# Adjacency and mirror transposes split into two 64-row halves, with row pairs sharing two PSUM banks

A Trainium2 kernel in raw Bass, reviewed for correctness before it was run.

## The reference

~~~python
import numpy as np
import jax
import jax.numpy as jnp
def _softmax(x, axis=-1):
    return jax.nn.softmax(x, axis=axis)
def _gelu(x):
    return jax.nn.gelu(x, approximate=True)
def _silu(x):
    return jax.nn.silu(x)
def _sigmoid(x):
    return jax.nn.sigmoid(x)
def _layernorm(x, axis=-1, eps=1e-05):
    m = jnp.mean(x, axis=axis, keepdims=True)
    v = jnp.var(x, axis=axis, keepdims=True)
    return (x - m) / jnp.sqrt(v + eps)
def _scatter_add(tgt, idx, src, axis=0):
    return tgt.at[idx].add(src)
def _segment_sum(src, seg, n):
    return jax.ops.segment_sum(src, seg, n)
kernel_name = 'mk_adj_resnorm_d1_adj_r2_8ff179'
def setup_inputs(seed: int=0):
    np.random.seed(seed)
    _w = jnp.asarray
    def _rec_inputs():
        import jax
        import jax.numpy as jnp
        _gk = jax.random.key(seed)
        x = -0.000929 + 1 * jax.random.normal(jax.random.fold_in(_gk, 1), (8, 2048, 64), jnp.float32)
        _w = (1.0 + jnp.arange(2048, dtype=jnp.float32)) ** (-0.5)
        _w = _w / _w.mean()
        _pij = jnp.clip(0.00390625 * _w[:, None] * _w[None, :], 0.0, 1.0)
        _a = jax.random.uniform(jax.random.fold_in(_gk, 2), (8, 2048, 2048)) < _pij
        _a = jnp.logical_or(_a, jnp.eye(2048, dtype=bool))
        _af = _a.astype(jnp.float32)
        _af = _af * jax.random.uniform(jax.random.fold_in(_gk, 3), (8, 2048, 2048), jnp.float32, 0.05, 1)
        adj = _af
        return (x, adj)
    x, adj = _rec_inputs()
    def _L0_gnn_setup():
        import jax, jax.numpy as jnp
        import numpy as np
        B, N, C, R = (4, 2048, 64, 16)
        EPS = 1e-12
        key = jax.random.key(seed)
        k_x, k_w, k_u = jax.random.split(key, 3)
        x = jax.random.normal(k_x, (B, N, C), dtype=jnp.float32)
        W = jax.random.uniform(k_w, (B, N, N), dtype=jnp.float32)
        U = 0.01 * jax.random.normal(k_u, (N, R), dtype=jnp.float32)
        w_scale = jnp.asarray(1.0, dtype=jnp.float32)
        return {'x': x, 'W': W, 'U': U, 'w_scale': w_scale}
    _L0_gnn_all = _L0_gnn_setup()
    _L0_gnn_in = {k: v for k, v in _L0_gnn_all.items() if k in ('U', 'w_scale')}
    del _L0_gnn_all
    return {'x': x, 'adj': adj, 'L0_gnn_U': _L0_gnn_in['U'], 'L0_gnn_w_scale': _L0_gnn_in['w_scale']}
def reference(x, adj, L0_gnn_U, L0_gnn_w_scale):
    import jax
    import jax.numpy as jnp
    def _L0_gnn_ref(x, W, U, w_scale):
        import jax, jax.numpy as jnp
        import numpy as np
        B, N, C, R = (4, 2048, 64, 16)
        EPS = 1e-12
        Ws = 0.5 * (W + jnp.swapaxes(W, -1, -2))
        A = jax.nn.sigmoid(U @ U.T)
        K = Ws * A[None, :, :]
        deg = jnp.maximum(K.sum(axis=-1), EPS)
        d = jax.lax.rsqrt(deg)
        K = K * d[:, :, None] * d[:, None, :]
        return w_scale * jnp.einsum('bnm,bmc->bnc', K, x)
    x = _layernorm(x + _L0_gnn_ref(x, adj, L0_gnn_U, L0_gnn_w_scale), axis=-1)
    return x
_drawn_inputs = setup_inputs
def setup_inputs(seed=0):
    import zlib
    import numpy as np
    out = dict(_drawn_inputs(seed))
    spreads = {}
    factors = {'L0_gnn_U': 64.0}
    for name, (base, spread) in spreads.items():
        noise = np.random.default_rng([zlib.crc32(name.encode()), seed]).standard_normal(out[name].shape)
        drawn = base * np.exp(spread * noise) if base else spread * noise
        out[name] = jnp.asarray(drawn.astype(out[name].dtype))
    for name, factor in factors.items():
        out[name] = (out[name] * factor).astype(out[name].dtype)
    return out
~~~

## The kernel before

This version passed the check below.

~~~python
from contextlib import ExitStack
import numpy as np
import concourse.bass as bass
from concourse import mybir
ALU = mybir.AluOpType
ACT = mybir.ActivationFunctionType
F32 = mybir.dt.float32
F32R = mybir.dt.float32r
AX_X = mybir.AxisListType.X
P = 128
G = 4
UW = G * P
DEG_EPS = 1e-12
LN_EPS = 1e-5
STEPS = [(0, 0), (1, 0), (1, 1), (2, 0), (3, 0), (2, 1), (3, 1), (3, 2), (2, 2), (3, 3)]
FIRST_LOADS = [u for i, j in STEPS for u in (((j, i), (i, j)) if i != j else ((i, j),))]
Z_GROUPS = [(0, G, 4), (G, 2 * G, 6), (2 * G, 3 * G, 8), (3 * G, 4 * G, 9)]
NZ = len(Z_GROUPS)
PAIRS = [((0, 0), (0, 1)), ((0, 2), (0, 3)), ((1, 0), (1, 1)), ((1, 2), (1, 3)),
         ((2, 0), (2, 1)), ((3, 0), (3, 1)), ((2, 2), (2, 3)), ((3, 2), (3, 3))]
PAIR_OF = {u: q for q, pair in enumerate(PAIRS) for u in pair}
Z_OF_PAIR = {0: 0, 2: 1, 4: 2, 5: 3}
LAST_PAIR_OF_Z = [1, 3, 6, 7]
LAST_PAIR_OF_BANK = [5, 7]
LOADS = [(0, 1), (0, 0)] + [u for pair in PAIRS[1:] for u in pair]
def lower_width(step, r):
    i, j = STEPS[step]
    return UW if i != j else P * (r + 1)
def upper_rows(step):
    return G if STEPS[step][0] != STEPS[step][1] else G - 1
LOWER = [(s, r) for s in range(len(STEPS)) for r in range(G)]
UPPER = [(s, r) for s in range(len(STEPS)) for r in range(upper_rows(s))]
NL, NU, NQ = len(LOWER), len(UPPER), len(PAIRS)
TW_RING, KT_RING = 4, 2
UPPERS_TO = [sum(upper_rows(t) for t in range(s + 1)) for s in range(len(STEPS))]
A_AT = [sum(lower_width(*g) for g in LOWER[:n]) for n in range(NL + 1)]
UPPER_LAG = 2
PRODUCT_ROWS = [29, 29, 31, 31, 37, 37, 37, 37, 41, 41, 41, 41, 45, 45, 45, 45, 45, 45, 48, 48, 48, 48, 48, 48, 53, 53, 57, 57, 62, 62, 62, 64]
DEG_ROWS = [25, 34, 40, 43]
Z_ROWS = [26, 37, 43, 45]
KEEP_ROW = 61
SCALE_ROW = 51
COPY_ROWS = [58, 65]
Y_ROWS = [64, 67]
Y_SCALE_ROWS = [64, 67]
ADD_ROWS = [71, 72, 73, 74]
MEAN_ROW = 76
CENTER_ROWS = [76, 77, 78, 79]
SQUARE_ROW = 80
VAR_ROW = 82
DIVIDE_ROWS = [86, 87, 88, 89]
STORE_PAIR = 6
LN_PARTS = 4
X_AFTER = 9
GATES = 3
OWN = sum(row < NL for row in PRODUCT_ROWS[G - 1::G])
def upper_row_of(s, r):
    return (s + 1) * G + r + UPPER_LAG
def gates_before(row):
    return min(NL, 1 + GATES * row // 2) if row else 0
def due(row, lag, clock):
    return clock == NL * lag + row
LAST_PAIRS = [n for n in PAIRS[OWN:] if n[0][1] == 0] + [n for n in PAIRS[OWN:] if n[0][1] != 0]
LAST_BANK0 = sum(n[0][1] == 0 for n in PAIRS[OWN:])
LAST_Y_CHUNK = 2
def kernel_body(nc, x, adj, u, w_scale, out):
    B, N, C = x.shape
    R = u.shape[1]
    NC = N // P
    NU_SIDE = N // UW
    assert N == NU_SIDE * UW and 2 * C == P and 4 * R <= P and NU_SIDE == 4
    with ExitStack() as ctx:
        def sb(name, shape, dt=F32, scope=ctx):
            return scope.enter_context(nc.sbuf_tensor(name, shape, dt))
        def sem(name):
            return ctx.enter_context(nc.semaphore(name))
        with ExitStack() as early:
            ut_a = sb("ut_a", [P, N], F32R, early)
            ut_b = sb("ut_b", [P, N], F32R, early)
            stack_a = sb("stack_a", [P, NC, P], F32, early)
            stack_b = sb("stack_b", [P, NC, P], F32, early)
        place = [(2, 2), (3, 3), (3, 2), (2, 3)]
        place += [n for n in FIRST_LOADS if n not in place]
        K = {n: sb(f"k_{n[0]}{n[1]}", [P, G, UW]) for n in place}
        A = sb("gate", [P, A_AT[NL]])
        xt = sb("xt", [P, NC, C])
        x_keep = sb("x_keep", [P, NC, C])
        z = sb("z", [P, NC, C])
        h = sb("h", [P, NC, C])
        y_sb = sb("y_sb", [P, 2, UW])
        ident = sb("ident", [P, P])
        deg_parts = sb("deg_parts", [P, NC, 5])
        deg = sb("deg", [P, NC])
        d = sb("d", [P, NC])
        f = sb("f", [P, NC])
        minus_half = sb("minus_half", [P, NC])
        mean = sb("mean", [P, NC])
        var = sb("var", [P, NC])
        rstd = sb("rstd", [P, NC])
        ws = sb("ws", [P, 1])
        u_sb = h[:, :, :].rearrange("p n c -> p (n c)")[:, 0:NC * R].rearrange("p (n r) -> p n r", n=NC)
        tw = ctx.enter_context(nc.psum_tensor("tw", [P, TW_RING, UW], F32))
        kt = ctx.enter_context(nc.psum_tensor("kt", [P, KT_RING, UW], F32))
        yp = ctx.enter_context(nc.psum_tensor("yp", [P, 2, UW], F32))
        tw_bank = [g % TW_RING for g in range(NL)]
        assert NL % TW_RING == 0 and NU % KT_RING == 0
        def h_last(k):
            return K[(1, 0)][:, k, :].rearrange("p (n c) -> p n c", c=C)
        loaded = {n: sem(f"loaded_{n[0]}{n[1]}") for n in LOADS}
        h_moved, ws_loaded, x_loaded = sem("h_moved"), sem("ws_loaded"), sem("x_loaded")
        x_kept = sem("x_kept")
        const_ready, ident_ready = sem("const_ready"), sem("ident_ready")
        high_ready, stack_ready = sem("high_ready"), sem("stack_ready")
        ut_done, ut_copied = sem("ut_done"), sem("ut_copied")
        uu_done, gate_ready = sem("uu_done"), sem("gate_ready")
        tw_done, sum_done, lower_done = sem("tw_done"), sem("sum_done"), sem("lower_done")
        kt_done, upper_done = sem("kt_done"), sem("upper_done")
        deg_summed, deg_ready, d_ready, z_ready = sem("deg_summed"), sem("deg_ready"), sem("d_ready"), sem("z_ready")
        prod_done, y_copied, yt_done = sem("prod_done"), sem("y_copied"), sem("yt_done")
        f_ready, y_scaled, h_ready = sem("f_ready"), sem("y_scaled"), sem("h_ready")
        h_summed, mean_ready, centered, squared = sem("h_summed"), sem("mean_ready"), sem("centered"), sem("squared")
        sq_summed, var_ready, rstd_ready, normed = sem("sq_summed"), sem("var_ready"), sem("rstd_ready"), sem("normed")
        UT_BANKS = [(yp, 0), (yp, 1), (tw, 0), (tw, 1), (tw, 2), (tw, 3), (kt, 0), (kt, 1)]
        first_unit = {m: min(q for q, pair in enumerate(PAIRS) for n in pair if n[1] == m) for m in range(NU_SIDE)}
        last_unit = {m: max(q for q, pair in enumerate(PAIRS) for n in pair if n[1] == m) for m in range(NU_SIDE)}
        def rows_of(t, b):
            return t[b, :, :].rearrange("(n p) c -> p n c", p=P)
        def per_row(v, n0, n1):
            return v[:, n0:n1].unsqueeze(2).broadcast_to([P, n1 - n0, C])
        block = ctx.enter_context(nc.Block())
        @block.sync
        def _(sp):
            def load_unit(b, n):
                i, j = n
                src = adj[b, i * UW:(i + 1) * UW, j * UW:(j + 1) * UW].rearrange("(g p) m -> p g m", p=P)
                sp.dma_start(K[n][:, :, :], src).then_inc(loaded[n], 16)
            sp.dma_start(u_sb, u.rearrange("(n p) r -> p n r", p=P)).then_inc(h_moved, 16)
            for k, n in enumerate(FIRST_LOADS):
                if k == X_AFTER:
                    sp.dma_start(xt[:, :, :], rows_of(x, 0)).then_inc(x_loaded, 16)
                if n in ((3, 2), (2, 3)):
                    sp.wait_ge(ut_done, 8)
                if n in ((2, 2), (3, 3)):
                    sp.wait_ge(uu_done, NL)
                load_unit(0, n)
            def load_pair(b, q):
                sp.wait_ge(prod_done, b * NQ + (q + 1 - NQ))
                for n in (LOADS[0:2] if q == 0 else PAIRS[q]):
                    load_unit(b, n)
            def store(b):
                sp.wait_ge(normed, LN_PARTS * (b + 1))
                sp.dma_start(rows_of(out, b), h[:, :, :]).then_inc(h_moved, 16)
            for q in range(NQ):
                load_pair(1, q)
            with sp.Fori(2, B) as b:
                for q in range(NQ):
                    load_pair(b, q)
                    if q == STORE_PAIR:
                        store(b - 2)
            store(B - 2)
            for k in range(2):
                sp.wait_ge(normed, LN_PARTS * (B - 1) + (k + 1))
                sp.dma_start(rows_of(out, B - 1)[:, 8 * k:8 * k + 8, :], h_last(k)).then_inc(h_moved, 16)
            sp.wait_ge(h_moved, 16 * (B + 2))
        @block.gpsimd
        def _(pool):
            nc.gpsimd.memset(ident[:, :], 0.0).then_inc(const_ready, 1)
            pool.wait_ge(const_ready, 1)
            nc.gpsimd.affine_select(out=ident[:, :], in_=ident[:, :], compare_op=ALU.not_equal, fill=1.0,
                                    base=0, pattern=[[-1, P]], channel_multiplier=1).then_inc(ident_ready, 1)
            nc.gpsimd.memset(minus_half[:, :], -0.5).then_inc(const_ready, 1)
            pool.wait_ge(const_ready, 2)
            def part(k):
                return slice(k * NC // LN_PARTS, (k + 1) * NC // LN_PARTS)
            def add_x(b, k):
                if k == 0:
                    pool.wait_ge(x_kept, b + 1)
                pool.wait_ge(y_scaled, 2 * b + (2 * k // LN_PARTS + 1))
                nc.gpsimd.tensor_tensor(h[:, part(k), :], h[:, part(k), :], x_keep[:, part(k), :],
                                        ALU.add).then_inc(h_ready, 1)
            def center(b, k):
                if k == 0:
                    pool.wait_ge(mean_ready, b + 1)
                nc.gpsimd.tensor_tensor(h[:, part(k), :], h[:, part(k), :],
                                        per_row(mean, part(k).start, part(k).stop),
                                        ALU.add).then_inc(centered, 1)
            def spread(b):
                pool.wait_ge(var_ready, b + 1)
                nc.gpsimd.tensor_tensor(rstd[:, :], var[:, :], minus_half[:, :], ALU.pow).then_inc(rstd_ready, 1)
            def divide(b, k):
                if k == 0:
                    pool.wait_ge(rstd_ready, b + 1)
                nc.gpsimd.tensor_tensor(h[:, part(k), :], h[:, part(k), :],
                                        per_row(rstd, part(k).start, part(k).stop),
                                        ALU.mult).then_inc(normed, 1)
            def degrees(b, k):
                pool.wait_ge(deg_ready, NZ * b + (k + 1))
                s = slice(*Z_GROUPS[k][:2])
                nc.gpsimd.tensor_tensor(d[:, s], deg[:, s], minus_half[:, s], ALU.pow).then_inc(d_ready, 1)
            def beside_row(b, row):
                pool.wait_ge(lower_done, b * NL + row)
            def beside(b, row, lag):
                for k in range(NZ):
                    if due(row, lag, DEG_ROWS[k]):
                        degrees(b, k)
                for k in range(LN_PARTS):
                    if due(row, lag, ADD_ROWS[k]):
                        beside_row(b + lag, row)
                        add_x(b, k)
                    if due(row, lag, CENTER_ROWS[k]):
                        beside_row(b + lag, row)
                        center(b, k)
                    if due(row, lag, DIVIDE_ROWS[k]):
                        beside_row(b + lag, row)
                        divide(b, k)
                if due(row, lag, VAR_ROW):
                    spread(b)
            def steps(b, lags):
                for row in range(NL):
                    for lag in range(lags - 1, -1, -1):
                        beside(b - lag, row, lag)
            steps(0, 1)
            steps(1, 2)
            with pool.Fori(2, B) as b:
                steps(b, 3)
            for k in range(NZ):
                if DEG_ROWS[k] >= NL:
                    degrees(B - 1, k)
            for k in range(LN_PARTS):
                if ADD_ROWS[k] >= 2 * NL:
                    add_x(B - 2, k)
            for k in range(LN_PARTS):
                if CENTER_ROWS[k] >= 2 * NL:
                    center(B - 2, k)
            if VAR_ROW >= 2 * NL:
                spread(B - 2)
            for k in range(LN_PARTS):
                if DIVIDE_ROWS[k] >= 2 * NL:
                    divide(B - 2, k)
            pool.wait_ge(normed, LN_PARTS * (B - 1))
            for k in range(2):
                pool.wait_ge(var_ready, B - 1 + (k + 1))
                s = slice(8 * k, 8 * k + 8)
                nc.gpsimd.tensor_tensor(rstd[:, s], var[:, s], minus_half[:, s], ALU.pow).then_inc(rstd_ready, 1)
        @block.tensor
        def _(pe):
            def bank_free(b, g, first):
                before = [n for n in range(g) if tw_bank[n] == tw_bank[g]]
                if before:
                    pe.wait_ge(sum_done, b * NL + (before[-1] + 1))
                elif not first:
                    last = max(n for n in range(NL) if tw_bank[n] == tw_bank[g])
                    pe.wait_ge(sum_done, b * NL + (last + 1 - NL))
            def transpose_adjacency(b, s, r, first):
                i, j = STEPS[s]
                g = s * G + r
                if r == 0:
                    pe.wait_ge(loaded[(j, i)], b * 16 + 16)
                bank_free(b, g, first)
                for c in range(lower_width(s, r) // P):
                    t = pe.transpose(tw[:, tw_bank[g], c * P:(c + 1) * P], K[(j, i)][:, c, r * P:(r + 1) * P],
                                     ident[:, :])
                t.then_inc(tw_done, 1)
            def transpose_rows(b, s, r, first):
                i, j = STEPS[s]
                g = UPPER.index((s, r))
                if r == 0:
                    pe.wait_ge(lower_done, b * NL + G * (s + 1))
                if not first or g >= KT_RING:
                    pe.wait_ge(upper_done, b * NU + (g + 1 - KT_RING))
                chunks = range(G) if i != j else range(r + 1, G)
                for k, c in enumerate(chunks):
                    t = pe.transpose(kt[:, g % KT_RING, k * P:(k + 1) * P], K[(i, j)][:, c, r * P:(r + 1) * P],
                                     ident[:, :])
                t.then_inc(kt_done, 1)
            def product(b, q, c, first):
                if c == 0:
                    if q in Z_OF_PAIR:
                        pe.wait_ge(z_ready, NZ * b + (Z_OF_PAIR[q] + 1))
                    if q == 0 and first:
                        pe.wait_ge(gate_ready, NL)
                    elif q < 2 and not first:
                        pe.wait_ge(y_scaled, 2 * b + (q - 1))
                for n, m in PAIRS[q]:
                    at = (m % 2) * C
                    t = pe.matmul(yp[at:at + C, m // 2, :], z[:, n * G + c, :], K[(n, m)][:, c, :],
                                  start=(q == first_unit[m] and c == 0), stop=(q == last_unit[m] and c == G - 1))
                if c == G - 1:
                    t.then_inc(prod_done, 1)
            def transpose_last_y(k):
                pe.wait_ge(y_copied, 2 * B - 2 + (k + 1))
                if k == 0:
                    pe.wait_ge(sum_done, B * NL)
                for c in range(G):
                    t = pe.transpose(tw[:, k, c * P:(c + 1) * P], K[(0, 0)][:, k, c * P:(c + 1) * P],
                                     ident[:, :])
                t.then_inc(yt_done, 1)
            def transpose_y(b, k):
                pe.wait_ge(y_copied, 2 * b + (k + 1))
                for c in range(G):
                    t = pe.transpose(yp[:, k, c * P:(c + 1) * P], y_sb[:, k, c * P:(c + 1) * P], ident[:, :])
                t.then_inc(yt_done, 1)
            def outer_product(g):
                s, r = LOWER[g]
                i, j = STEPS[s]
                if g >= 2:
                    pe.wait_ge(gate_ready, g - 1)
                w = lower_width(s, r)
                pe.matmul(yp[:, g % 2, 0:w], ut_a[:, (i * G + r) * P:(i * G + r + 1) * P],
                          ut_b[:, j * UW:j * UW + w], start=True, stop=True).then_inc(uu_done, 1)
            def products_at(b, row, lag, first):
                for at in range(NQ * G):
                    if due(row, lag, PRODUCT_ROWS[at]):
                        product(b, at // G, at % G, first)
            def uppers_at(b, row, lag, first):
                for up in UPPER:
                    if due(row, lag, upper_row_of(*up)):
                        transpose_rows(b, *up, first)
            def steps(b, lags):
                for row in range(NL):
                    transpose_adjacency(b, *LOWER[row], lags == 1)
                    for lag in range(lags):
                        for k in range(2):
                            if due(row, lag, Y_ROWS[k]):
                                transpose_y(b - lag, k)
                    if lags == 1:
                        for g in range(gates_before(row), gates_before(row + 1)):
                            outer_product(g)
                    for lag in range(lags - 1, -1, -1):
                        products_at(b - lag, row, lag, lags - lag == 1)
                    for lag in range(lags - 1, -1, -1):
                        uppers_at(b - lag, row, lag, lags - lag == 1)
            pe.wait_ge(ident_ready, 1)
            for k, (dst, bank) in enumerate(UT_BANKS):
                if k < 2:
                    pe.wait_ge(stack_ready, k + 1)
                src = (stack_a, stack_b)[k % 2]
                for n in range(G):
                    t = pe.transpose(dst[:, bank, n * P:(n + 1) * P], src[:, G * (k // 2) + n, :], ident[:, :])
                t.then_inc(ut_done, 1)
            pe.wait_ge(ut_copied, 8)
            steps(0, 1)
            steps(1, 2)
            with pe.Fori(2, B) as b:
                steps(b, 3)
            for row in range(NL):
                uppers_at(B - 1, row, 1, False)
            for q, pair in enumerate(LAST_PAIRS):
                if pair in PAIRS and PAIRS.index(pair) in Z_OF_PAIR:
                    pe.wait_ge(z_ready, NZ * (B - 1) + (Z_OF_PAIR[PAIRS.index(pair)] + 1))
                for c in range(G):
                    if q == LAST_BANK0 and c == LAST_Y_CHUNK:
                        transpose_last_y(0)
                    for n, m in pair:
                        at = (m % 2) * C
                        t = pe.matmul(yp[at:at + C, m // 2, :], z[:, n * G + c, :], K[(n, m)][:, c, :],
                                      start=False, stop=(q in (LAST_BANK0 - 1, NQ - OWN - 1) and c == G - 1))
                t.then_inc(prod_done, 1)
            transpose_last_y(1)
        @block.scalar
        def _(act):
            def gate_row(g):
                w = lower_width(*LOWER[g])
                act.wait_ge(uu_done, g + 1)
                nc.scalar.activation(A[:, A_AT[g]:A_AT[g] + w], yp[:, g % 2, 0:w],
                                     ACT.Sigmoid).then_inc(gate_ready, 1)
            def upper_row(b, s, r):
                i, j = STEPS[s]
                g = UPPER.index((s, r))
                c0, part = (0, i) if i != j else (P * (r + 1), 4)
                n = j * G + r
                act.wait_ge(kt_done, b * NU + (g + 1))
                nc.scalar.activation(K[(j, i)][:, r, c0:UW], kt[:, g % KT_RING, 0:UW - c0], ACT.Copy,
                                     accum_out=deg_parts[:, n, part:part + 1]).then_inc(upper_done, 1)
            def copy_y(b, k, first):
                act.wait_ge(prod_done, b * NQ + (LAST_PAIR_OF_BANK[k] + 1))
                if not first:
                    act.wait_ge(sq_summed, b)
                nc.scalar.activation(y_sb[:, k, :], yp[:, k, :], ACT.Copy).then_inc(y_copied, 1)
            def square(b):
                act.wait_ge(centered, LN_PARTS * (b + 1))
                nc.scalar.activation(y_sb[:, :, :].rearrange("p k w -> p (k w)"),
                                     h[:, :, :].rearrange("p n c -> p (n c)"), ACT.Square).then_inc(squared, 1)
            def keep_x(b, first):
                act.wait_ge(x_loaded, b * 16 + 16)
                if not first:
                    act.wait_ge(h_ready, LN_PARTS * b)
                nc.scalar.activation(x_keep[:, :, :].rearrange("p n c -> p (n c)"),
                                     xt[:, :, :].rearrange("p n c -> p (n c)"), ACT.Copy).then_inc(x_kept, 1)
            def load_x(b):
                act.dma_start(xt[:, :, :], rows_of(x, b)).then_inc(x_loaded, 16)
            def uppers_at(b, row, lag):
                for up in UPPER:
                    if due(row, lag, upper_row_of(*up)):
                        upper_row(b, *up)
            def beside(b, row, lag, first):
                if due(row, lag, KEEP_ROW):
                    keep_x(b, first)
                    act.wait_ge(z_ready, NZ * (b + 1))
                    act.wait_ge(x_kept, b + 1)
                    load_x(b + 1)
                for k in range(2):
                    if due(row, lag, COPY_ROWS[k]):
                        copy_y(b, k, first)
                if due(row, lag, SQUARE_ROW):
                    square(b)
            def steps(b, lags):
                for row in range(NL):
                    if lags == 1:
                        for g in range(gates_before(row), gates_before(row + 1)):
                            gate_row(g)
                    for lag in range(lags - 1, -1, -1):
                        uppers_at(b - lag, row, lag)
                    for lag in range(lags - 1, -1, -1):
                        beside(b - lag, row, lag, lags - lag == 1)
            act.dma_start(ws[:, :], w_scale.partition_broadcast(P)).then_inc(ws_loaded, 16)
            for k in range(4):
                act.wait_ge(ut_done, 2 * k + 2)
                src, bank = UT_BANKS[2 * k + 1]
                nc.scalar.activation(ut_b[:, k * UW:(k + 1) * UW], src[:, bank, :], ACT.Copy).then_inc(ut_copied, 1)
            steps(0, 1)
            steps(1, 2)
            with act.Fori(2, B) as b:
                steps(b, 3)
            for row in range(NL):
                uppers_at(B - 1, row, 1)
            if SQUARE_ROW >= 2 * NL:
                square(B - 2)
            for k in range(2):
                act.wait_ge(prod_done, B * NQ - (len(LAST_PAIRS) - LAST_BANK0 if k == 0 else 0))
                nc.scalar.activation(K[(0, 0)][:, k, :], yp[:, k, :], ACT.Copy).then_inc(y_copied, 1)
                act.wait_ge(centered, LN_PARTS * (B - 1) + (k + 1))
                nc.scalar.activation(K[(0, 1)][:, k, :], K[(1, 0)][:, k, :], ACT.Square).then_inc(squared, 1)
        @block.vector
        def _(dve):
            def add_row(b, g):
                s, r = LOWER[g]
                w = lower_width(s, r)
                row = K[STEPS[s]][:, r, 0:w]
                if r == 0:
                    dve.wait_ge(loaded[STEPS[s]], b * 16 + 16)
                dve.wait_ge(tw_done, b * NL + (g + 1))
                nc.vector.tensor_tensor(row, tw[:, tw_bank[g], 0:w], row, ALU.add).then_inc(sum_done, 1)
            def gate_product(b, g, first):
                s, r = LOWER[g]
                i, j = STEPS[s]
                w = lower_width(s, r)
                row = K[(i, j)][:, r, 0:w]
                if first:
                    dve.wait_ge(gate_ready, g + 1)
                dve.wait_ge(sum_done, b * NL + (g + 1))
                nc.vector.tensor_tensor_reduce(row, row, A[:, A_AT[g]:A_AT[g] + w], 1.0, 0.0, ALU.mult, ALU.add,
                                               deg_parts[:, i * G + r, j:j + 1]).then_inc(lower_done, 1)
            def sum_degrees(b, k):
                n0, n1, top = Z_GROUPS[k]
                dve.wait_ge(lower_done, b * NL + G * (top + 1))
                dve.wait_ge(upper_done, b * NU + UPPERS_TO[top])
                nc.vector.tensor_reduce(deg[:, n0:n1], deg_parts[:, n0:n1, :], AX_X, ALU.add).then_inc(deg_summed, 1)
                dve.wait_ge(deg_summed, NZ * b + (k + 1))
                nc.vector.tensor_scalar(deg[:, n0:n1], deg[:, n0:n1], 0.5, DEG_EPS, ALU.mult,
                                        ALU.max).then_inc(deg_ready, 1)
            def make_z(b, k, first):
                n0, n1, _ = Z_GROUPS[k]
                dve.wait_ge(d_ready, NZ * b + (k + 1))
                dve.wait_ge(x_loaded, b * 16 + 16)
                if not first:
                    dve.wait_ge(prod_done, b * NQ + (LAST_PAIR_OF_Z[k] + 1 - NQ))
                nc.vector.tensor_tensor(z[:, n0:n1, :], xt[:, n0:n1, :], per_row(d, n0, n1),
                                        ALU.mult).then_inc(z_ready, 1)
            def scale(b):
                dve.wait_ge(d_ready, NZ * b + NZ)
                nc.vector.tensor_scalar(f[:, :], d[:, :], ws[:, 0:1], 0.5, ALU.mult, ALU.mult).then_inc(f_ready, 1)
            def scale_y(b, k):
                if k == 0:
                    dve.wait_ge(f_ready, b + 1)
                    dve.wait_ge(h_moved, b * 16 + 16)
                dve.wait_ge(yt_done, 2 * b + (k + 1))
                src = yp[:, k, :].rearrange("p (c half e) -> p half c e", c=G, half=2)
                fk = f[:, 8 * k:8 * k + 8].rearrange("p (half c) -> p half c", half=2).unsqueeze(3)
                dst = h[:, 8 * k:8 * k + 8, :].rearrange("p (half c) e -> p half c e", half=2)
                nc.vector.tensor_tensor(dst, src, fk.broadcast_to([P, 2, G, C]),
                                        ALU.mult).then_inc(y_scaled, 1)
            def row_mean(b):
                dve.wait_ge(h_ready, LN_PARTS * (b + 1))
                nc.vector.tensor_reduce(mean[:, :], h[:, :, :], AX_X, ALU.add).then_inc(h_summed, 1)
                dve.wait_ge(h_summed, b + 1)
                nc.vector.tensor_scalar(mean[:, :], mean[:, :], -1.0 / C, None, ALU.mult).then_inc(mean_ready, 1)
            def row_var(b):
                dve.wait_ge(squared, b + 1)
                nc.vector.tensor_reduce(var[:, :], y_sb[:, :, :].rearrange("p k (n c) -> p (k n) c", c=C), AX_X,
                                        ALU.add).then_inc(sq_summed, 1)
                dve.wait_ge(sq_summed, b + 1)
                nc.vector.tensor_scalar(var[:, :], var[:, :], 1.0 / C, LN_EPS, ALU.mult,
                                        ALU.add).then_inc(var_ready, 1)
            def beside(b, row, lag, first):
                for k in range(2):
                    if due(row, lag, Y_SCALE_ROWS[k]):
                        scale_y(b, k)
                if due(row, lag, MEAN_ROW):
                    row_mean(b)
                if due(row, lag, VAR_ROW):
                    row_var(b)
                for k in range(NZ):
                    if due(row, lag, DEG_ROWS[k]):
                        sum_degrees(b, k)
                    if due(row, lag, Z_ROWS[k]):
                        make_z(b, k, first)
                if due(row, lag, SCALE_ROW):
                    scale(b)
            def steps(b, lags):
                for g in range(NL):
                    add_row(b, g)
                    if g:
                        gate_product(b, g - 1, lags == 1)
                    elif lags > 1:
                        gate_product(b - 1, NL - 1, lags == 2)
                    for lag in range(lags - 1, -1, -1):
                        beside(b - lag, g, lag, lags - lag == 1)
            def finish_last(k):
                s, hk, done = slice(8 * k, 8 * k + 8), h_last(k), B - 1 + (k + 1)
                parts_done = LN_PARTS * (B - 1) + (k + 1)
                dve.wait_ge(yt_done, 2 * B - 2 + (k + 1))
                src = tw[:, k, :].rearrange("p (c half e) -> p half c e", c=G, half=2)
                fk = f[:, s].rearrange("p (half c) -> p half c", half=2).unsqueeze(3)
                nc.vector.tensor_tensor(hk.rearrange("p (half c) e -> p half c e", half=2), src,
                                        fk.broadcast_to([P, 2, G, C]), ALU.mult).then_inc(y_scaled, 1)
                dve.wait_ge(y_scaled, 2 * B - 2 + (k + 1))
                nc.vector.tensor_tensor(hk, hk, xt[:, s, :], ALU.add).then_inc(h_ready, 1)
                dve.wait_ge(h_ready, parts_done)
                if k == 0:
                    dve.wait_ge(centered, LN_PARTS * (B - 1))
                nc.vector.tensor_reduce(mean[:, s], hk, AX_X, ALU.add).then_inc(h_summed, 1)
                dve.wait_ge(h_summed, done)
                nc.vector.tensor_scalar(mean[:, s], mean[:, s], -1.0 / C, None, ALU.mult).then_inc(mean_ready, 1)
                dve.wait_ge(mean_ready, done)
                nc.vector.tensor_tensor(hk, hk, per_row(mean, 8 * k, 8 * k + 8), ALU.add).then_inc(centered, 1)
                dve.wait_ge(squared, done)
                if k == 0:
                    dve.wait_ge(rstd_ready, B - 1)
                nc.vector.tensor_reduce(var[:, s], K[(0, 1)][:, k, :].rearrange("p (n c) -> p n c", c=C), AX_X,
                                        ALU.add).then_inc(sq_summed, 1)
                dve.wait_ge(sq_summed, done)
                nc.vector.tensor_scalar(var[:, s], var[:, s], 1.0 / C, LN_EPS, ALU.mult,
                                        ALU.add).then_inc(var_ready, 1)
                dve.wait_ge(rstd_ready, done)
                nc.vector.tensor_tensor(hk, hk, per_row(rstd, 8 * k, 8 * k + 8), ALU.mult).then_inc(normed, 1)
            nc.vector.memset(deg_parts[:, :, :], 0.0)
            nc.vector.memset(stack_a[:, :, 4 * R:P], 0.0)
            nc.vector.memset(stack_b[:, :, 4 * R:P], 0.0)
            dve.wait_ge(h_moved, 16)
            for part, t in ((0, stack_a), (2, stack_a), (0, stack_b), (1, stack_b)):
                last = nc.vector.tensor_copy(t[:, :, part * R:(part + 1) * R].bitcast(F32R), u_sb)
            last.then_inc(high_ready, 1)
            dve.wait_ge(high_ready, 1)
            high = stack_a[:, :, 0:R]
            for t, parts in ((stack_a, (1, 3)), (stack_b, (2, 3))):
                for part in parts:
                    last = nc.vector.tensor_tensor(t[:, :, part * R:(part + 1) * R], u_sb, high, ALU.subtract)
                last.then_inc(stack_ready, 1)
            for k in range(4):
                dve.wait_ge(ut_done, 2 * k + 1)
                src, bank = UT_BANKS[2 * k]
                nc.vector.tensor_copy(ut_a[:, k * UW:(k + 1) * UW], src[:, bank, :]).then_inc(ut_copied, 1)
            dve.wait_ge(ws_loaded, 16)
            steps(0, 1)
            steps(1, 2)
            with dve.Fori(2, B) as b:
                steps(b, 3)
            gate_product(B - 1, NL - 1, False)
            for k in range(NZ):
                if DEG_ROWS[k] >= NL:
                    sum_degrees(B - 1, k)
                if Z_ROWS[k] >= NL:
                    make_z(B - 1, k, False)
            for k in range(2):
                if Y_SCALE_ROWS[k] >= 2 * NL:
                    scale_y(B - 2, k)
            if MEAN_ROW >= 2 * NL:
                row_mean(B - 2)
            if VAR_ROW >= 2 * NL:
                row_var(B - 2)
            scale(B - 1)
            dve.wait_ge(f_ready, B)
            for k in range(2):
                finish_last(k)
_INS = ["x", "adj", "L0_gnn_U", "L0_gnn_w_scale"]
def kernel(**inputs):
    import concourse.bacc as bacc
    from concourse.bass_utils import run_bass_kernel_spmd
    nc = bacc.Bacc("TRN2", target_bir_lowering=False, num_devices=1, dynamic_dma_scratch_size=4096)
    arrays, args = {}, []
    for name in _INS:
        a = np.ascontiguousarray(inputs[name])
        if a.ndim == 0:
            a = a.reshape(1)
        arrays[f"in_{name}_dram"] = a
        args.append(nc.dram_tensor(f"in_{name}_dram", a.shape, mybir.dt.from_np(a.dtype), kind="ExternalInput").ap())
    shape = inputs["x"].shape
    args.append(nc.dram_tensor("out_dram", shape, mybir.dt.from_np(np.dtype("float32")), kind="ExternalOutput").ap())
    kernel_body(nc, *args)
    result = run_bass_kernel_spmd(nc, [arrays], core_ids=[0])
    return result.results[0]["out_dram"]
~~~

## The change

Each 128x128 PE transpose of an adjacency or mirror block becomes two 64-row transposes on the upper and lower row groups of the array, so that the halves can run side by side. The halves write different PSUM banks, and two consecutive output rows share a bank pair, 256 columns each per bank. The VectorE add and the ScalarE mirror copy reassemble whole rows through a `p c h e` view over both banks. PE now issues rows in pairs, the waits move to pair granularity, and a `banks_taken` increment after the waits holds the PE sequencer before the first half is issued.

~~~diff
--- before.py
+++ after.py
@@ -8,9 +8,11 @@
 F32R = mybir.dt.float32r
 AX_X = mybir.AxisListType.X
 P = 128
 G = 4
+H = P // 2
 UW = G * P
+HALF_ROW = UW // 2
 DEG_EPS = 1e-12
 LN_EPS = 1e-5
 STEPS = [(0, 0), (1, 0), (1, 1), (2, 0), (3, 0), (2, 1), (3, 1), (3, 2), (2, 2), (3, 3)]
 FIRST_LOADS = [u for i, j in STEPS for u in (((j, i), (i, j)) if i != j else ((i, j),))]
@@ -102,8 +104,13 @@
         tw = ctx.enter_context(nc.psum_tensor("tw", [P, TW_RING, UW], F32))
         kt = ctx.enter_context(nc.psum_tensor("kt", [P, KT_RING, UW], F32))
         yp = ctx.enter_context(nc.psum_tensor("yp", [P, 2, UW], F32))
         tw_bank = [g % TW_RING for g in range(NL)]
+        def tw_banks(g):
+            return [tw[:, tw_bank[g] // 2 * 2 + h, :] for h in range(2)]
+        def whole_rows(t, slot, chunks):
+            return (t[:, :, HALF_ROW * slot:HALF_ROW * slot + H * chunks]
+                    .rearrange("p h (c e) -> p c h e", e=H))
         assert NL % TW_RING == 0 and NU % KT_RING == 0
         def h_last(k):
             return K[(1, 0)][:, k, :].rearrange("p (n c) -> p n c", c=C)
         loaded = {n: sem(f"loaded_{n[0]}{n[1]}") for n in LOADS}
@@ -114,8 +121,9 @@
         ut_done, ut_copied = sem("ut_done"), sem("ut_copied")
         uu_done, gate_ready = sem("uu_done"), sem("gate_ready")
         tw_done, sum_done, lower_done = sem("tw_done"), sem("sum_done"), sem("lower_done")
         kt_done, upper_done = sem("kt_done"), sem("upper_done")
+        banks_taken = sem("banks_taken")
         deg_summed, deg_ready, d_ready, z_ready = sem("deg_summed"), sem("deg_ready"), sem("d_ready"), sem("z_ready")
         prod_done, y_copied, yt_done = sem("prod_done"), sem("y_copied"), sem("yt_done")
         f_ready, y_scaled, h_ready = sem("f_ready"), sem("y_scaled"), sem("h_ready")
         h_summed, mean_ready, centered, squared = sem("h_summed"), sem("mean_ready"), sem("centered"), sem("squared")
@@ -250,30 +258,37 @@
                     pe.wait_ge(sum_done, b * NL + (before[-1] + 1))
                 elif not first:
                     last = max(n for n in range(NL) if tw_bank[n] == tw_bank[g])
                     pe.wait_ge(sum_done, b * NL + (last + 1 - NL))
+            def transpose_halves(dst, at, blocks):
+                for k, block in enumerate(blocks):
+                    for h in range(2):
+                        t = pe.transpose(dst[h][:, at + k * H:at + (k + 1) * H], block[H * h:H * h + H, :],
+                                         ident[H * h:H * h + H, H * h:H * h + H])
+                return t
             def transpose_adjacency(b, s, r, first):
                 i, j = STEPS[s]
-                g = s * G + r
                 if r == 0:
                     pe.wait_ge(loaded[(j, i)], b * 16 + 16)
-                bank_free(b, g, first)
-                for c in range(lower_width(s, r) // P):
-                    t = pe.transpose(tw[:, tw_bank[g], c * P:(c + 1) * P], K[(j, i)][:, c, r * P:(r + 1) * P],
-                                     ident[:, :])
-                t.then_inc(tw_done, 1)
+                bank_free(b, s * G + r + 1, first)
+                pe.sem_inc(banks_taken, 1)
+                for row in (r, r + 1):
+                    g = s * G + row
+                    transpose_halves(tw_banks(g), HALF_ROW * (g % 2),
+                                     [K[(j, i)][:, c, row * P:(row + 1) * P] for c in range(lower_width(s, row) // P)]
+                                     ).then_inc(tw_done, 1)
             def transpose_rows(b, s, r, first):
                 i, j = STEPS[s]
                 g = UPPER.index((s, r))
                 if r == 0:
                     pe.wait_ge(lower_done, b * NL + G * (s + 1))
-                if not first or g >= KT_RING:
-                    pe.wait_ge(upper_done, b * NU + (g + 1 - KT_RING))
-                chunks = range(G) if i != j else range(r + 1, G)
-                for k, c in enumerate(chunks):
-                    t = pe.transpose(kt[:, g % KT_RING, k * P:(k + 1) * P], K[(i, j)][:, c, r * P:(r + 1) * P],
-                                     ident[:, :])
-                t.then_inc(kt_done, 1)
+                if not first or g:
+                    pe.wait_ge(upper_done, b * NU + g)
+                pe.sem_inc(banks_taken, 1)
+                for row in range(r, min(r + 2, upper_rows(s))):
+                    transpose_halves([kt[:, h, :] for h in range(2)], HALF_ROW * (row % 2),
+                                     [K[(i, j)][:, c, row * P:(row + 1) * P]
+                                      for c in (range(G) if i != j else range(row + 1, G))]).then_inc(kt_done, 1)
             def product(b, q, c, first):
                 if c == 0:
                     if q in Z_OF_PAIR:
                         pe.wait_ge(z_ready, NZ * b + (Z_OF_PAIR[q] + 1))
@@ -313,13 +328,14 @@
                     if due(row, lag, PRODUCT_ROWS[at]):
                         product(b, at // G, at % G, first)
             def uppers_at(b, row, lag, first):
                 for up in UPPER:
-                    if due(row, lag, upper_row_of(*up)):
+                    if up[1] % 2 == 0 and due(row, lag, upper_row_of(*up)):
                         transpose_rows(b, *up, first)
             def steps(b, lags):
                 for row in range(NL):
-                    transpose_adjacency(b, *LOWER[row], lags == 1)
+                    if row % 2 == 0:
+                        transpose_adjacency(b, *LOWER[row], lags == 1)
                     for lag in range(lags):
                         for k in range(2):
                             if due(row, lag, Y_ROWS[k]):
                                 transpose_y(b - lag, k)
@@ -368,10 +384,11 @@
                 i, j = STEPS[s]
                 g = UPPER.index((s, r))
                 c0, part = (0, i) if i != j else (P * (r + 1), 4)
                 n = j * G + r
-                act.wait_ge(kt_done, b * NU + (g + 1))
-                nc.scalar.activation(K[(j, i)][:, r, c0:UW], kt[:, g % KT_RING, 0:UW - c0], ACT.Copy,
+                act.wait_ge(kt_done, b * NU + (g - r % 2 + min(2, upper_rows(s) - r // 2 * 2)))
+                nc.scalar.activation(K[(j, i)][:, r, c0:UW].rearrange("p (c h e) -> p c h e", h=2, e=H),
+                                     whole_rows(kt[:, 0:2, :], r % 2, (UW - c0) // P), ACT.Copy,
                                      accum_out=deg_parts[:, n, part:part + 1]).then_inc(upper_done, 1)
             def copy_y(b, k, first):
                 act.wait_ge(prod_done, b * NQ + (LAST_PAIR_OF_BANK[k] + 1))
                 if not first:
@@ -435,13 +452,14 @@
         def _(dve):
             def add_row(b, g):
                 s, r = LOWER[g]
                 w = lower_width(s, r)
-                row = K[STEPS[s]][:, r, 0:w]
+                row = K[STEPS[s]][:, r, 0:w].rearrange("p (c h e) -> p c h e", h=2, e=H)
                 if r == 0:
                     dve.wait_ge(loaded[STEPS[s]], b * 16 + 16)
-                dve.wait_ge(tw_done, b * NL + (g + 1))
-                nc.vector.tensor_tensor(row, tw[:, tw_bank[g], 0:w], row, ALU.add).then_inc(sum_done, 1)
+                dve.wait_ge(tw_done, b * NL + (g // 2 * 2 + 2))
+                nc.vector.tensor_tensor(row, whole_rows(tw[:, tw_bank[g] // 2 * 2:tw_bank[g] // 2 * 2 + 2, :], g % 2, w // P),
+                                        row, ALU.add).then_inc(sum_done, 1)
             def gate_product(b, g, first):
                 s, r = LOWER[g]
                 i, j = STEPS[s]
                 w = lower_width(s, r)
~~~

## The check

The check is the build for the chip, then a run in the instruction-level simulator with its race detector on. The run must end, and the outputs must be finite and agree with the reference within bounds. The ways it can end:

A. it passes
B. a data race: two accesses to the same memory (SBUF, PSUM or DRAM) that nothing orders, a PSUM bank conflict among them
C. a semaphore race: a wait that different increments can meet, or an increment or clear that is not ordered with a wait and can change what the wait sees
D. deadlock or hang: instructions wait on each other for ever, whether the build finds the cycle, the simulator stops, or the run times out
E. NaN or inf turns up in an output or on the way
F. wrong values: finite, but they differ from the reference by more than the check allows
G. a read of memory that was never written or still holds another tile's data, or an access out of bounds
H. the build refuses the kernel: no space, an operand or instruction that the hardware rules do not allow, or a check of the builder such as low-precision accumulation
I. the chip stops the program with an error

## The review, before the run

**Layout.** `transpose_halves` reads 64 partitions by 128 columns and writes `[128, 64]` at `at + k * H` in bank `h`. Block k, half h, element e is therefore column `128k + 64h + e` of the transposed row. `whole_rows` builds `p c h e` from `p h (c e)`, and the SBUF row is split `(c h e)`, so the two orders agree. Four blocks of 64 columns fill exactly `HALF_ROW` = 256, so slot 1 never overlaps slot 0.

Slots also agree across engines. PE uses `g % 2` and `row % 2`; the readers use `g % 2` and `r % 2`, and G is even. The identity slice `ident[H*h:H*h+H, H*h:H*h+H]` is a true 64x64 identity on the data's own partitions.

**tw banks.** Pairs alternate between banks 0,1 and 2,3. `bank_free(b, s * G + r + 1, first)` waits for the odd row of the pair that last used those banks. For rows 4,5 it needs `sum_done` of 2; for rows 0,1 of a later trip, `b*40 - 2`, which is rows up to 37. Both earlier readers have then finished. DVE waits for `g // 2 * 2 + 2`, so it never reads a bank while the partner row is being written.

**kt banks.** There is now a single slot pair, and PE waits `upper_done >= b*NU + g`, which means every earlier mirror row. ScalarE waits for the whole pair. In an off-diagonal step the rows need g0+2, g0+2, g0+4, g0+4. In a diagonal step they need g0+2, g0+2, g0+3, which handles the unpaired third row.

**Increments.** `tw_done` still rises 40 per batch, and `kt_done` and `upper_done` 36. `banks_taken` is never waited on, so no wait can be met wrongly by it.

**Deadlock.** The tightest place is DVE row 43 (row 3 of the next trip), which waits for mirror (9,2), issued by PE at row 4. PE first transposes rows 4,5, needing `sum_done` 2 of the new batch; DVE has already added rows 0..3. Then (9,2) needs (9,1), which ScalarE copies at row 3, after the pair issued at PE row 2. This closes.

In the first batch, PE row 8 needs mirror (0,1) from ScalarE row 7. ScalarE first runs gates 11 and 12, whose outer products PE issued at row 7. This closes too. The tail loop issues (8,2), (9,0) and (9,2) in order.

**Adjacency data hazards.** The odd row is now read earlier. `loaded[(j, i)]` is awaited at r == 0 and covers the whole unit. On diagonal units, PE reads blocks (c,r) with c <= r while DVE writes (r, 0..r). The shared block (r,r) is written only after `tw_done`.

**Mirror data hazards.** The `lower_done` wait at r == 0 covers all four rows. Diagonal mirror writes land above the diagonal and PE reads below it.

**Uninitialised reads.** Only the `chunks` just written are read; the empty slot of a three-row step is not touched.

**Operands.** The add has three free dimensions, as the existing `scale_y` has. The Trainium skill's advanced details page allows one instruction to read several PSUM banks. `accum_out` over three free dimensions is new here, but it still sums the same elements.

**Row tiles.** The skill's PSUM page forbids different row tiles writing one bank at once. Half 0 always goes to the even bank and half 1 to the odd one. The completion increment sits only on the last half; the skill's TensorE page says matmuls finish in program order, so it covers the other half. The waits precede `pe.sem_inc(banks_taken, 1)`, so neither half can slip past a wait carried by the other.

**Least trust.** The least certain place is the PE ordering model around the half-array transposes: one increment for two row tiles, and `pe.sem_inc` as a gate. Next is the builder's acceptance of the 4-D activation with `accum_out`. No line of code contradicts either.

Chances: A 0.73, B 0.10, C 0.02, D 0.03, E 0.01, F 0.03, G 0.01, H 0.06, I 0.01.
Forecast: A.

## The result

The version passed the check. It also gave the right result on a Trainium2 chip.

## An earlier try

An earlier version of this change failed with a data race:

~~~text
PsumBankConflict: PSUM bank conflict (core 0): PE WRITE(tw) and the earlier PE WRITE(tw) both use PSUM bank 0, partitions 0-31, and nothing orders them: the earlier instruction is PE instruction #33 and engine PE is only synchronized with PE instructions through #32. PSUM collision: two Tensor Engine matmuls from different row tiles (stationary operands at SBUF partitions 0 and 64, tiling mode 64x128) write the same PSUM bank quadrant (partitions 0-127 and 0-127) without ordering. The PE array runs different row tiles of one tiling mode concurrently; on trn2 this is NRT error 1004 (PSUM_COLLISION) at 4 or more fp32 columns per matmul and silently wrong sums at 1-2 columns. Order the two with a semaphore wait, or put them on different banks. (neuron-cc's scheduler fences such pairs, in a pass concourse does not run; Tile serializes the accesses to each PSUM bank.)
Prior Instruction I-420 :  PE Matmult wait:S[loaded_00]>=16 out=[dt.float32@tw_set:[[2048, 128], [1, 64]]] in=[dt.float32@ident_set:[[128, 64], [1, 64]], dt.float32@k_00_set:[[2048, 64], [1, 128]]] start_tensor_calc=True stop_tensor_calc=True is_transpose=True tile_size=(64, 128) tile_position=(0, 0) 
[cut]
~~~

From that version to this one:

~~~diff
--- before.py
+++ after.py
@@ -11,6 +11,7 @@
 G = 4
 H = P // 2
 UW = G * P
+HALF_ROW = UW // 2
 DEG_EPS = 1e-12
 LN_EPS = 1e-5
 STEPS = [(0, 0), (1, 0), (1, 1), (2, 0), (3, 0), (2, 1), (3, 1), (3, 2), (2, 2), (3, 3)]
@@ -104,6 +105,11 @@
         kt = ctx.enter_context(nc.psum_tensor("kt", [P, KT_RING, UW], F32))
         yp = ctx.enter_context(nc.psum_tensor("yp", [P, 2, UW], F32))
         tw_bank = [g % TW_RING for g in range(NL)]
+        def tw_banks(g):
+            return [tw[:, tw_bank[g] // 2 * 2 + h, :] for h in range(2)]
+        def whole_rows(t, slot, chunks):
+            return (t[:, :, HALF_ROW * slot:HALF_ROW * slot + H * chunks]
+                    .rearrange("p h (c e) -> p c h e", e=H))
         assert NL % TW_RING == 0 and NU % KT_RING == 0
         def h_last(k):
             return K[(1, 0)][:, k, :].rearrange("p (n c) -> p n c", c=C)
@@ -116,6 +122,7 @@
         uu_done, gate_ready = sem("uu_done"), sem("gate_ready")
         tw_done, sum_done, lower_done = sem("tw_done"), sem("sum_done"), sem("lower_done")
         kt_done, upper_done = sem("kt_done"), sem("upper_done")
+        banks_taken = sem("banks_taken")
         deg_summed, deg_ready, d_ready, z_ready = sem("deg_summed"), sem("deg_ready"), sem("d_ready"), sem("z_ready")
         prod_done, y_copied, yt_done = sem("prod_done"), sem("y_copied"), sem("yt_done")
         f_ready, y_scaled, h_ready = sem("f_ready"), sem("y_scaled"), sem("h_ready")
@@ -248,57 +255,39 @@
             def bank_free(b, g, first):
                 before = [n for n in range(g) if tw_bank[n] == tw_bank[g]]
                 if before:
-                    sums = b * NL + (before[-1] + 1)
-                    pe.wait_ge(ident_ready, 1)
-                    pe.wait_ge(sum_done, sums)
+                    pe.wait_ge(sum_done, b * NL + (before[-1] + 1))
                 elif not first:
                     last = max(n for n in range(NL) if tw_bank[n] == tw_bank[g])
-                    sums = b * NL + (last + 1 - NL)
-                    pe.wait_ge(ident_ready, 1)
-                    pe.wait_ge(sum_done, sums)
-            def half(dst, src, h):
-                return pe.transpose(dst[:, H * h:H * h + H], src[H * h:H * h + H, :],
-                                    ident[H * h:H * h + H, H * h:H * h + H])
-            def transpose_two(a, b, done):
-                for h in range(2):
-                    for k in range(max(len(a), len(b))):
-                        if k < len(a):
-                            t = half(*a[k], h)
-                            if h == 1 and k == len(a) - 1:
-                                t.then_inc(done, 1)
-                        if k < len(b):
-                            t = half(*b[k], 1 - h)
-                            if h == 1 and k == len(b) - 1:
-                                t.then_inc(done, 1)
-            def adjacency_blocks(s, r):
-                i, j = STEPS[s]
-                return [(tw[:, tw_bank[s * G + r], c * P:(c + 1) * P], K[(j, i)][:, c, r * P:(r + 1) * P])
-                        for c in range(lower_width(s, r) // P)]
+                    pe.wait_ge(sum_done, b * NL + (last + 1 - NL))
+            def transpose_halves(dst, at, blocks):
+                for k, block in enumerate(blocks):
+                    for h in range(2):
+                        t = pe.transpose(dst[h][:, at + k * H:at + (k + 1) * H], block[H * h:H * h + H, :],
+                                         ident[H * h:H * h + H, H * h:H * h + H])
+                return t
             def transpose_adjacency(b, s, r, first):
                 i, j = STEPS[s]
                 if r == 0:
                     pe.wait_ge(loaded[(j, i)], b * 16 + 16)
                 bank_free(b, s * G + r + 1, first)
-                transpose_two(adjacency_blocks(s, r), adjacency_blocks(s, r + 1), tw_done)
-            def row_blocks(s, r):
+                pe.sem_inc(banks_taken, 1)
+                for row in (r, r + 1):
+                    g = s * G + row
+                    transpose_halves(tw_banks(g), HALF_ROW * (g % 2),
+                                     [K[(j, i)][:, c, row * P:(row + 1) * P] for c in range(lower_width(s, row) // P)]
+                                     ).then_inc(tw_done, 1)
+            def transpose_rows(b, s, r, first):
                 i, j = STEPS[s]
-                bank = UPPER.index((s, r)) % KT_RING
-                return [(kt[:, bank, k * P:(k + 1) * P], K[(i, j)][:, c, r * P:(r + 1) * P])
-                        for k, c in enumerate(range(G) if i != j else range(r + 1, G))]
-            def transpose_rows(b, s, r, first):
-                g, two = UPPER.index((s, r)), r + 1 < upper_rows(s)
+                g = UPPER.index((s, r))
                 if r == 0:
                     pe.wait_ge(lower_done, b * NL + G * (s + 1))
-                free_from = b * NU + (g + two + 1 - KT_RING)
-                pe.wait_ge(ident_ready, 1)
-                if not first or g + two >= KT_RING:
-                    pe.wait_ge(upper_done, free_from)
-                if not two:
-                    transpose_two(row_blocks(s, r), [], kt_done)
-                elif len(row_blocks(s, r)) == len(row_blocks(s, r + 1)):
-                    transpose_two(row_blocks(s, r), row_blocks(s, r + 1), kt_done)
-                else:
-                    transpose_two(row_blocks(s, r + 1), row_blocks(s, r), kt_done)
+                if not first or g:
+                    pe.wait_ge(upper_done, b * NU + g)
+                pe.sem_inc(banks_taken, 1)
+                for row in range(r, min(r + 2, upper_rows(s))):
+                    transpose_halves([kt[:, h, :] for h in range(2)], HALF_ROW * (row % 2),
+                                     [K[(i, j)][:, c, row * P:(row + 1) * P]
+                                      for c in (range(G) if i != j else range(row + 1, G))]).then_inc(kt_done, 1)
             def product(b, q, c, first):
                 if c == 0:
                     if q in Z_OF_PAIR:
@@ -322,10 +311,10 @@
                                      ident[:, :])
                 t.then_inc(yt_done, 1)
             def transpose_y(b, k):
-                copies = 2 * b + (k + 1)
-                pe.wait_ge(ident_ready, 1)
-                pe.wait_ge(y_copied, copies)
-                transpose_two([(yp[:, k, c * P:(c + 1) * P], y_sb[:, k, c * P:(c + 1) * P]) for c in range(G)], [], yt_done)
+                pe.wait_ge(y_copied, 2 * b + (k + 1))
+                for c in range(G):
+                    t = pe.transpose(yp[:, k, c * P:(c + 1) * P], y_sb[:, k, c * P:(c + 1) * P], ident[:, :])
+                t.then_inc(yt_done, 1)
             def outer_product(g):
                 s, r = LOWER[g]
                 i, j = STEPS[s]
@@ -396,8 +385,9 @@
                 g = UPPER.index((s, r))
                 c0, part = (0, i) if i != j else (P * (r + 1), 4)
                 n = j * G + r
-                act.wait_ge(kt_done, b * NU + (g + 1 + (r % 2 == 0 and r + 1 < upper_rows(s))))
-                nc.scalar.activation(K[(j, i)][:, r, c0:UW], kt[:, g % KT_RING, 0:UW - c0], ACT.Copy,
+                act.wait_ge(kt_done, b * NU + (g - r % 2 + min(2, upper_rows(s) - r // 2 * 2)))
+                nc.scalar.activation(K[(j, i)][:, r, c0:UW].rearrange("p (c h e) -> p c h e", h=2, e=H),
+                                     whole_rows(kt[:, 0:2, :], r % 2, (UW - c0) // P), ACT.Copy,
                                      accum_out=deg_parts[:, n, part:part + 1]).then_inc(upper_done, 1)
             def copy_y(b, k, first):
                 act.wait_ge(prod_done, b * NQ + (LAST_PAIR_OF_BANK[k] + 1))
@@ -463,11 +453,12 @@
             def add_row(b, g):
                 s, r = LOWER[g]
                 w = lower_width(s, r)
-                row = K[STEPS[s]][:, r, 0:w]
+                row = K[STEPS[s]][:, r, 0:w].rearrange("p (c h e) -> p c h e", h=2, e=H)
                 if r == 0:
                     dve.wait_ge(loaded[STEPS[s]], b * 16 + 16)
-                dve.wait_ge(tw_done, b * NL + (g + 1))
-                nc.vector.tensor_tensor(row, tw[:, tw_bank[g], 0:w], row, ALU.add).then_inc(sum_done, 1)
+                dve.wait_ge(tw_done, b * NL + (g // 2 * 2 + 2))
+                nc.vector.tensor_tensor(row, whole_rows(tw[:, tw_bank[g] // 2 * 2:tw_bank[g] // 2 * 2 + 2, :], g % 2, w // P),
+                                        row, ALU.add).then_inc(sum_done, 1)
             def gate_product(b, g, first):
                 s, r = LOWER[g]
                 i, j = STEPS[s]
~~~

## Which parts matter

Each of these was run through the same check:

- the change without its part at lines 269 to 317 (from `if not first or g >= KT_RING:`) of the kernel before: failed with a data race ("PsumBankConflict: PSUM bank conflict (core 0): PE WRITE(kt) and the earlier Activation READ(kt) both use PSUM bank 4, partitions 0-31, and nothing orders them: the earlier instruction is Activation instruction #20 and engine PE is only synchronized with Activation instructions through #18. Two engines may not access one 2048-byte PSUM bank within the same 32-partition quadrant at the same time, reads included and whether or not their bytes overlap (here partitions 0-127 on Activation and 0-127 on PE): the bank is one single-ported RAM per partition and t")
- the change without its part at lines 372 to 443 (from `act.wait_ge(kt_done, b * NU + (g + 1))`) of the kernel before: failed with a data race ("PsumBankConflict: PSUM bank conflict (core 0): DVE READ(tw) and the earlier PE WRITE(tw) both use PSUM bank 0, partitions 0-31, and nothing orders them: the earlier instruction is PE instruction #37 and engine DVE is only synchronized with PE instructions through #34. Two engines may not access one 2048-byte PSUM bank within the same 32-partition quadrant at the same time, reads included and whether or not their bytes overlap (here partitions 0-127 on PE and 0-127 on DVE): the bank is one single-ported RAM per partition and the hardware does not arbitrat")

## Why

**Two row tiles, one bank.** This is the place the earlier try decides. There, one block's two halves went into adjacent columns of one bank (`dst[:, H * h:H * h + H]`). The tool reported row tiles "at SBUF partitions 0 and 64, tiling mode 64x128" writing PSUM bank 0 without ordering.

The passing version picks the bank by the half: `dst[h]`, with `tw_banks(g)` or `[kt[:, h, :] for h in range(2)]`. In tw, half 0 only meets banks 0 and 2 and half 1 only banks 1 and 3. In kt each half has its own bank. That is the tool's second remedy, "put them on different banks".

**The readers.** Each row now lies across two banks, and both rows of a pair share them. A reader must therefore wait for the whole pair: `tw_done` at `g // 2 * 2 + 2`.

The run with the old readers shows the slip. There DVE row 0 goes on after `tw_done` 1. Eight UT banks of four transposes give PE #1 to #32, so row 0 is #33 and #34, and row 1 is #35 to #38. Row 1's half-0 writes to bank 0 are #35 and #37. The report names #37, with DVE synchronized through #34, which fits this count.

**Refilling kt.** There is one bank pair and no second one to turn to, so PE waits `pe.wait_ge(upper_done, b * NU + g)`, meaning every earlier mirror row. The run with the old PE side kept `g + 1 - KT_RING`, one row less. ScalarE row 1 reads both banks, so a PE write for row 2 can meet that read. The tool reported PE WRITE(kt) against Activation READ(kt) on bank 4.

**Refilling tw.** `bank_free(b, s * G + r + 1, first)` asks for the odd row that last used the pair. For rows 4 and 5 that is `sum_done` 2; for rows 0 and 1 of a later batch it is `b*40 - 2`, which covers rows up to 37. Passing the even row would ask for one less and leave DVE's last read of the pair unordered (not run).

**Unpaired diagonal rows.** Diagonal steps have three mirror rows, so `UPPER` indices lose their even alignment. The code takes slots from `row % 2` and `r % 2`, and waits for `g - r % 2 + min(2, upper_rows(s) - r // 2 * 2)`. Copying DVE's `g // 2 * 2 + 2` would make g=2 wait for `kt_done` 4. The fourth increment comes from step 1's first row, later in PE's order. PE holds that row until `upper_done` is 3, which ScalarE's g=2 itself supplies. That would deadlock (not run).

**Values.** Block k, half h, element e lands at `128k + 64h + e`. The PSUM view `p c h e` and the SBUF split `(c h e)` name the same order. Each identity slice is a diagonal 64x64 block.

**Not settled.** No run removes `pe.sem_inc(banks_taken, 1)` alone. The earlier try had repeated `ident_ready` waits in a similar place and failed for another reason, so whether the increment is needed stays open. Both runs with a part left out mix old and new layouts. They show that the PE side and the reader side must change together, not that each line is needed. The step from the earlier try also returned `transpose_y` to whole transposes; that is not isolated either.

## On a chip

The version also gave the right result on a Trainium2 chip, so the half-row transposes and the reads across two banks are not a simulator-only success. One right result does not prove that every ordering is safe under other timing. The tool's message for the earlier try says colliding row tiles give error 1004 at 4 or more fp32 columns per matmul; each half here writes 64. Nothing shown says whether the change is faster.

## The review in hindsight

The review was right. The deciding step was its row-tile paragraph: "Half 0 always goes to the even bank and half 1 to the odd one." The earlier try failed on exactly that point, with both halves in one bank. Its bank paragraphs also name two of the waits that the runs with parts left out lacked: DVE waiting for the pair, and PE waiting for "every earlier mirror row".

One claim is firmer than its support. "The waits precede `pe.sem_inc(banks_taken, 1)`, so neither half can slip past a wait carried by the other" gives the increment a job that no run isolates. The review did list `pe.sem_inc` as a gate under least trust, so the doubt was stated, though not resolved. Its worry about the 4-D activation with `accum_out` is closed by the pass.

## What to carry to other kernels

When a matmul or transpose is split into row tiles, follow each tile to its PSUM bank: two different row tiles of one tiling mode must not write one bank quadrant without ordering, even at disjoint columns. When rows begin to share banks, move the producer's refill wait and every reader's wait to the size of the shared group, and change both sides together. Where groups can be odd in size, check that slots and the rounding of wait counts to a group's end come from the position inside the group and not from the parity of a running index.
